# A change to a kernel

A Trainium2 kernel in Tile for eight cores. Each change is traced through the code before it is run; then its result is given, and at the end why.

## The inputs

From the reference program:

~~~python
kernel_name = 'mk_seq_preln_d1_jaxref_r8_c281ae'
~~~

The reference program's inputs, by name, type and shape, before any split over the cores:

~~~text
L0_attn_hidden_states: bfloat16 [16, 512, 128]
L0_attn_Wq: bfloat16 [128, 128]
L0_attn_bq: bfloat16 [128]
L0_attn_Wk: bfloat16 [128, 128]
L0_attn_bk: bfloat16 [128]
L0_attn_Wv: bfloat16 [128, 128]
L0_attn_bv: bfloat16 [128]
L0_attn_Wo: bfloat16 [128, 128]
L0_attn_bo: bfloat16 [128]
L0_attn_rel_bias: bfloat16 [32, 16]
L0_ffn_W1: bfloat16 [8, 128, 512]
L0_ffn_b1: bfloat16 [8, 512]
L0_ffn_W2: bfloat16 [8, 512, 128]
L0_ffn_b2: bfloat16 [8, 128]
L0_ffn_Wg: bfloat16 [128, 8]
L0_ffn_bg: bfloat16 [8]
~~~

## The kernel

This version passes the check below. Lines that stand in the diff are not repeated here, as marked.

~~~python
import ml_dtypes
import numpy as np
from concourse import mybir
F32 = mybir.dt.float32
BF16 = mybir.dt.bfloat16
I32 = mybir.dt.int32
U32 = mybir.dt.uint32
ALU = mybir.AluOpType
ACT = mybir.ActivationFunctionType
P = 128
NB = 2
S = 512
D = 128
H = 16
HD = 8
E = 8
F = 512
KT = 4
G = 4
NBUCK = 32
BW = 188
WLEN = 320
# ... lines 23 to 28 stand in the diff
X = "L0_ffn_"
def input_shard_spec():
    return {"L0_attn_hidden_states": (("core_a", "core_b", "hbm"), None, None)}
def constants():
    ident = np.eye(P, dtype=np.float32)
    row = np.arange(P) % 32
    pos = np.arange(S)
    mk = np.zeros((P, S), np.float32)
    mq = np.zeros((P, S), np.float32)
    mk[row < 8] = 1.0
    mq[row < 8] = 1.0
    for m in range(3):
        for base in (8, 11):
# ... lines 42 to 48 stand in the diff
    cols[:, 2] = row == 14
    cols[:, 3] = (row >= 8) & (row < 14)
    onehot = np.zeros((P, WLEN), np.float32)
    for xx in range(WLEN):
        rp = max(xx - 127, 0)
        bk = max(i for i in range(NBUCK) if BUCKET_START[i] <= rp)
        onehot[bk, xx] += 1.0
# ... lines 56 to 62 stand in the diff
    x_in = ins[W + "hidden_states"]
    v, sc, pe, gp = nc.vector, nc.scalar, nc.tensor, nc.gpsimd
    cnp = constants()
    ctab = nc.inline_tensor(cnp, name="consts")
    from contextlib import ExitStack
    with ExitStack() as st:
        cp = st.enter_context(tc.sbuf_pool(name="cp", bufs=1))
        wk = st.enter_context(tc.sbuf_pool(name="wk", bufs=2))
# ... lines 71 to 163 stand in the diff
            y = wk.tile([P, n], F32, name="y" + nm)
# ... lines 165 to 171 stand in the diff
            return y
        def layernorm(src, dst, nm):
            st6 = wk.tile([P, KT, 6], F32, name="st" + nm)
            mv = wk.tile([P, KT, 2], F32, name="mv" + nm)
            for t in range(KT):
                v.bn_stats(out=st6[:, t, :], in_=src[:, t, :])
                v.bn_aggr(out=mv[:, t, :], in_=st6[:, t, :])
            y = rstd_of(mv[:, :, 1], KT, nm)
            for t in range(KT):
                v.tensor_scalar(out=dst[:, t, :], in0=src[:, t, :], scalar1=mv[:, t, 0:1], scalar2=y[:, t:t + 1],
                                op0=ALU.subtract, op1=ALU.mult)
        def transpose4(src, dst, add):
            tp = small.tile([P, KT, P], BF16, name="sm")
            for t in range(KT):
                pe.transpose(tp[:, t, :], src[:, t, :], ident)
            flat = tp[:].rearrange("p t q -> p (t q)")
            if add:
                v.tensor_scalar(out=dst, in0=flat, scalar1=add, scalar2=None, op0=ALU.add)
            else:
                v.tensor_copy(out=dst, in_=flat)
# ... lines 192 to 280 stand in the diff
            lg = wk.tile([P, KT, E], F32, name="lg")
            v.tensor_tensor(out=lg[:], in0=ps[:], in1=gconst[:].unsqueeze(1).to_broadcast([P, KT, E]), op=ALU.add)
            mx = wk.tile([P, KT, 8], F32, name="mx")
# ... lines 284 to 306 stand in the diff
            for t in range(KT):
                pe.transpose(tp[:, t, :], cbb[:, t, :], ident)
            cbT = wk.tile([E, KT, P], BF16, name="cbT")
            v.tensor_copy(out=cbT[:], in_=tp[:])
            ps2 = small.tile([P, KT, D], F32, name="sm")
            for t in range(KT):
# ... lines 313 to 412 stand in the diff
def rev(t, first, n):
    import concourse.bass as bass
    base = t[:, first * P + P - 1:first * P + P]
    ap = [list(base.ap[0])] + ([[P, n]] if n > 1 else []) + [[-1, P]]
    return bass.AP(tensor=base.tensor, offset=base.offset, ap=ap)
def bc(vec):
    return vec[:].unsqueeze(0).to_broadcast([P, vec.shape[0]])
def toep_ap(t, n):
    import concourse.bass as bass
    base = t[:, 0:n]
    return bass.AP(tensor=base.tensor, offset=base.offset, ap=[[1, P], [WLEN, H], [1, n]])
~~~

## The check

Each version is built for the chip and then run in the instruction-level simulator with its race detector on. The run must end, and the outputs must be finite and agree with the reference within bounds. A version can fail by a data race, a semaphore race, a deadlock, NaN or inf, wrong values, a read of memory that it has not written, or a refusal by the build. The simulator fills memory that was never written with NaN and refuses most reads of bytes that still belong to an earlier tile. Tile gives a tile its slot at its first write; tiles of one tag take their slots in the order in which the code first writes them, while other ready work may be reordered; a deadlock over slots is found when the kernel is built.

## Change 1, to the kernel above

~~~diff
--- before.py
+++ after.py
@@ -23,6 +23,7 @@
 BUCKET_START = [0, 1, 2, 3, 4, 5, 6, 7, 8, 9, 10, 11, 12, 13, 14, 15, 16, 18, 20, 21, 23, 25, 27, 30,
                 32, 35, 39, 42, 46, 50, 54, 59]
 KROWS = 15
+CW = P + 8 + WLEN + 2 * KT * E
 SCALE = float(1.0 / np.sqrt(HD))
 EPS = 1e-5
 W = "L0_attn_"
@@ -42,7 +43,6 @@
             mk[row == base + m] = (pos // P == m + 1).astype(np.float32)
             mq[row == base + m] = (pos < P * (m + 1)).astype(np.float32)
     mk[row == 14] = 1.0
-    neg = np.full((P, P), -1.0 / 128, np.float32)
     cols = np.zeros((P, 8), np.float32)
     cols[:, 0] = (row >= 8) & (row < 11)
     cols[:, 1] = (row >= 11) & (row < 14)
@@ -56,7 +56,7 @@
         onehot[NBUCK - 1, xx] -= 1.0
     iota = np.tile(np.arange(E, dtype=np.float32), (P, KT))
     half = np.tile(np.where(np.arange(E) % 2 == 0, 1.0, 0.5), (P, KT))
-    return np.concatenate([ident, mk, mq, neg, cols, onehot, iota, half], axis=1).astype(ml_dtypes.bfloat16)
+    return np.concatenate([ident, cols, onehot, iota, half, mk, mq], axis=1).astype(ml_dtypes.bfloat16)
 def kernel(tc, ins, outs):
     nc = tc.nc
     out = outs[0]
@@ -71,93 +71,106 @@
         big = st.enter_context(tc.psum_pool(name="big", bufs=3))
         small = st.enter_context(tc.psum_pool(name="small", bufs=2))
         dr = st.enter_context(tc.tile_pool(name="dr", bufs=1, space=nc_dram()))
+        cs = cp.tile([P, CW], BF16, name="cs")
+        masks = cp.tile([P, 2 * S], BF16, name="masks")
         x_sb = [cp.tile([P, KT, D], BF16, name=f"x{b}") for b in range(NB)]
-        for b in range(NB):
-            for hf in range(2):
-                eng = nc.sync if hf == 0 else nc.scalar
-                eng.dma_start(out=x_sb[b][:, 2 * hf:2 * hf + 2, :],
-                              in_=x_in[b].rearrange("(t p) d -> p t d", p=P)[:, 2 * hf:2 * hf + 2, :])
-        cs = cp.tile([P, cnp.shape[1]], BF16, name="cs")
-        nc.sync.dma_start(out=cs[:], in_=ctab[:, :])
-        o = 0
-        ident = cs[:, o:o + P]; o += P
-        mk = cs[:, o:o + S]; o += S
-        mq = cs[:, o:o + S]; o += S
-        neg = cs[:, o:o + P]; o += P
-        ccols = cs[:, o:o + 8]; o += 8
-        onehot = cs[0:NBUCK, o:o + WLEN]; o += WLEN
-        iota = cs[:, o:o + KT * E].rearrange("p (t e) -> p t e", e=E); o += KT * E
-        halfm = cs[:, o:o + KT * E].rearrange("p (t e) -> p t e", e=E)
+        x_pm = [cp.tile([P, KT, D], BF16, name=f"xp{b}") for b in range(NB)]
         rb = cp.tile([NBUCK, H], BF16, name="rb")
-        nc.scalar.dma_start(out=rb[:], in_=ins[W + "rel_bias"][:, :])
         wqk = cp.tile([P, 2, D], BF16, name="wqk")
-        nc.sync.dma_start(out=wqk[:, 0, :], in_=ins[W + "Wq"][:, :])
-        nc.scalar.dma_start(out=wqk[:, 1, :], in_=ins[W + "Wk"][:, :])
-        bqk = cp.tile([P, 2, G], BF16, name="bqk")
-        v.memset(bqk[:], 0.0)
-        for t, nm in enumerate(("bq", "bk")):
-            src = ins[W + nm][:].rearrange("(g i j) -> i j g", i=4, j=HD)
-            for i in range(4):
-                (nc.sync if t == 0 else nc.scalar).dma_start(out=bqk[32 * i:32 * i + HD, t, :], in_=src[i])
+        bqk8 = cp.tile([8, 32], BF16, name="bqk8")
         wv = cp.tile([P, D], BF16, name="wv")
-        nc.sync.dma_start(out=wv[:], in_=ins[W + "Wv"][:, :])
         wo = cp.tile([P, D], BF16, name="wo")
-        nc.scalar.dma_start(out=wo[:], in_=ins[W + "Wo"][:, :])
         rows = cp.tile([P, 2, D], BF16, name="rows")
-        nc.sync.dma_start(out=rows[:, 0, :], in_=ins[W + "bv"][:].unsqueeze(0).partition_broadcast(P) if False else bc(ins[W + "bv"]))
-        nc.sync.dma_start(out=rows[:, 1, :], in_=bc(ins[W + "bo"]))
         bgr = cp.tile([P, E], BF16, name="bgr")
-        nc.sync.dma_start(out=bgr[:], in_=bc(ins[X + "bg"]))
         w1 = cp.tile([P, E, F], BF16, name="w1")
         w2 = cp.tile([P, E, KT, D], BF16, name="w2")
-        for q in range(4):
-            nc.sync.dma_start(out=w1[:, 2 * q:2 * q + 2, :],
-                              in_=ins[X + "W1"][2 * q:2 * q + 2].rearrange("e d f -> d e f"))
-            for e in (2 * q, 2 * q + 1):
-                nc.sync.dma_start(out=w2[:, e], in_=ins[X + "W2"][e].rearrange("(t p) d -> p t d", p=P))
         wg = cp.tile([P, E], BF16, name="wg")
-        nc.sync.dma_start(out=wg[:], in_=ins[X + "Wg"][:, :])
         b1 = cp.tile([E, F], BF16, name="b1")
-        nc.sync.dma_start(out=b1[:], in_=ins[X + "b1"][:, :])
         b2 = cp.tile([E, D], BF16, name="b2")
-        nc.sync.dma_start(out=b2[:], in_=ins[X + "b2"][:, :])
+        def load_x(b, hf, eng):
+            eng.dma_start(out=x_sb[b][:, 2 * hf:2 * hf + 2, :],
+                          in_=x_in[b].rearrange("(t p) d -> p t d", p=P)[:, 2 * hf:2 * hf + 2, :])
+        load_x(0, 0, nc.sync)
+        load_x(0, 1, nc.scalar)
+        nc.sync.dma_start(out=cs[:], in_=ctab[:, 0:CW])
+        nc.scalar.dma_start(out=rb[:], in_=ins[W + "rel_bias"][:, :])
+        nc.scalar.dma_start(out=wqk[:, 0, :], in_=ins[W + "Wq"][:, :])
+        nc.scalar.dma_start(out=wqk[:, 1, :], in_=ins[W + "Wk"][:, :])
+        nc.sync.dma_start(out=bqk8[0:4, :], in_=ins[W + "bq"][:].rearrange("(g i) -> g i", g=G))
+        nc.sync.dma_start(out=bqk8[4:8, :], in_=ins[W + "bk"][:].rearrange("(g i) -> g i", g=G))
+        nc.sync.dma_start(out=masks[:], in_=ctab[:, CW:CW + 2 * S])
+        ident = cs[:, 0:P]
+        ccols = cs[:, P:P + 8]
+        onehot = cs[0:NBUCK, P + 8:P + 8 + WLEN]
+        o = P + 8 + WLEN
+        iota = cs[:, o:o + KT * E].rearrange("p (t e) -> p t e", e=E)
+        halfm = cs[:, o + KT * E:o + 2 * KT * E].rearrange("p (t e) -> p t e", e=E)
+        mk = masks[:, 0:S]
+        mq = masks[:, S:2 * S]
         sc.preload_act_table_set("exp_and_others")
         wpad = cp.tile([P, 2, G, P], BF16, name="wpad")
         gp.memset(wpad[:], 0.0)
+        neg = cp.tile([P, P], BF16, name="neg")
+        gp.memset(neg[:], -1.0 / 128)
+        bpad = cp.tile([8, 4, 32], BF16, name="bpad")
+        gp.memset(bpad[:], 0.0)
+        va = [cp.tile([P, KT, H, HD + 1], BF16, name=f"va{b}") for b in range(NB)]
+        for b in range(NB):
+            gp.memset(va[b][:, :, :, HD:HD + 1], 1.0)
+        rbx = cp.tile([NBUCK, G, 4, 32], BF16, name="rbx")
+        gp.tensor_copy(out=rbx[:], in_=rb[:].rearrange("b (g i) -> b g i", g=G).unsqueeze(3).to_broadcast([NBUCK, G, 4, 32]))
         for t in range(2):
             gp.tensor_copy(out=wpad[:, t].rearrange("p g (i r) -> p g i r", r=32)[:, :, :, 0:HD],
                            in_=wqk[:, t].rearrange("p (g i j) -> p g i j", g=G, i=4))
-        wps = small.tile([H, WLEN], F32, name="sm")
-        pe.matmul(wps[:], lhsT=rb[:], rhs=onehot, start=True, stop=True)
-        wexp = cp.tile([H, WLEN], BF16, name="wexp")
-        sc.activation(wexp[:], wps[:], ACT.Exp, scale=8.0)
-        wdr = dr.tile([H, WLEN], BF16, name="wdr")
-        nc.sync.dma_start(out=wdr[:], in_=wexp[:])
+        gp.tensor_copy(out=bpad[:, :, 0:HD], in_=bqk8[:].rearrange("a (i j) -> a i j", j=HD))
         eb = cp.tile([P, H, BW], BF16, name="eb")
-        toep = toep_ap(wdr, BW)
-        for q in range(2):
-            nc.sync.dma_start(out=eb[:, 8 * q:8 * q + 8, :], in_=toep[:, 8 * q:8 * q + 8, :])
-        rbx = cp.tile([NBUCK, G, 4, 32], BF16, name="rbx")
-        v.tensor_copy(out=rbx[:], in_=rb[:].rearrange("b (g i) -> b g i", g=G).unsqueeze(3).to_broadcast([NBUCK, G, 4, 32]))
-        rps = small.tile([P, G, NBUCK], F32, name="sm")
-        for g in range(G):
-            pe.matmul(rps[:, g, :], lhsT=rbx[:, g].rearrange("b i r -> b (i r)"), rhs=ident[0:NBUCK, 0:NBUCK], start=True, stop=True)
         cvec = cp.tile([P, 2, G], F32, name="cvec")
-        cc = cp.tile([P, G], F32, name="cc")
-        cl = cp.tile([P, G], F32, name="cl")
-        chi = cp.tile([P, G], BF16, name="chi")
-        r0 = cp.tile([P, G], F32, name="r0")
-        v.tensor_copy(out=r0[:], in_=rps[:, :, NBUCK - 1])
-        v.tensor_tensor(out=cc[:], in0=rps[:, :, 0], in1=r0[:], op=ALU.subtract)
-        v.tensor_scalar(out=cc[:], in0=cc[:], scalar1=8.0 / SCALE, scalar2=None, op0=ALU.mult)
-        v.tensor_copy(out=chi[:], in_=cc[:])
-        v.tensor_tensor(out=cl[:], in0=cc[:], in1=chi[:], op=ALU.subtract)
-        ccf = cp.tile([P, 8], F32, name="ccf")
-        v.tensor_copy(out=ccf[:], in_=ccols)
-        v.scalar_tensor_tensor(out=cvec[:, 1, :], in0=chi[:], scalar=ccf[:, 0:1], in1=bqk[:, 1, :], op0=ALU.mult, op1=ALU.add)
-        v.scalar_tensor_tensor(out=cvec[:, 1, :], in0=cl[:], scalar=ccf[:, 1:2], in1=cvec[:, 1, :], op0=ALU.mult, op1=ALU.add)
-        v.tensor_scalar(out=cvec[:, 1, :], in0=cvec[:, 1, :], scalar1=ccf[:, 2:3], scalar2=None, op0=ALU.add)
-        v.tensor_scalar(out=cvec[:, 0, :], in0=bqk[:, 0, :], scalar1=ccf[:, 3:4], scalar2=None, op0=ALU.add)
+        def relbias():
+            wps = small.tile([H, WLEN], F32, name="sm")
+            pe.matmul(wps[:], lhsT=rb[:], rhs=onehot, start=True, stop=True)
+            wexp = cp.tile([H, WLEN], BF16, name="wexp")
+            sc.activation(wexp[:], wps[:], ACT.Exp, scale=8.0)
+            wdr = dr.tile([H, WLEN], BF16, name="wdr")
+            nc.scalar.dma_start(out=wdr[:], in_=wexp[:])
+            for q in range(4):
+                (nc.sync if q % 2 else nc.scalar).dma_start(out=eb[:, 4 * q:4 * q + 4, :], in_=toep_ap(wdr, BW)[:, 4 * q:4 * q + 4, :])
+        def columns():
+            rps = small.tile([P, G, NBUCK], F32, name="sm")
+            for g in range(G):
+                pe.matmul(rps[:, g, :], lhsT=rbx[:, g].rearrange("b i r -> b (i r)"), rhs=ident[0:NBUCK, 0:NBUCK], start=True, stop=True)
+            bps = small.tile([P, 2, G], F32, name="sm")
+            pe.matmul(bps[:].rearrange("p t g -> p (t g)"), lhsT=bpad[:].rearrange("a i r -> a (i r)"), rhs=ident[0:8, 0:8], start=True, stop=True)
+            ccf = cp.tile([P, 8], F32, name="ccf")
+            v.tensor_copy(out=ccf[:], in_=ccols)
+            cc = cp.tile([P, G], F32, name="cc")
+            r31 = cp.tile([P, G], F32, name="r31")
+            chi = cp.tile([P, G], BF16, name="chi")
+            cl = cp.tile([P, G], F32, name="cl")
+            v.tensor_scalar(out=r31[:], in0=rps[:, :, NBUCK - 1], scalar1=8.0 / SCALE, scalar2=None, op0=ALU.mult)
+            v.tensor_scalar(out=cvec[:, 0, :], in0=bps[:, 0, :], scalar1=ccf[:, 3:4], scalar2=None, op0=ALU.add)
+            v.scalar_tensor_tensor(out=cc[:], in0=rps[:, :, 0], scalar=8.0 / SCALE, in1=r31[:], op0=ALU.mult, op1=ALU.subtract)
+            v.tensor_scalar(out=cvec[:, 1, :], in0=bps[:, 1, :], scalar1=ccf[:, 2:3], scalar2=None, op0=ALU.add)
+            v.tensor_copy(out=chi[:], in_=cc[:])
+            v.tensor_tensor(out=cl[:], in0=cc[:], in1=chi[:], op=ALU.subtract)
+            v.scalar_tensor_tensor(out=cvec[:, 1, :], in0=chi[:], scalar=ccf[:, 0:1], in1=cvec[:, 1, :], op0=ALU.mult, op1=ALU.add)
+            v.scalar_tensor_tensor(out=cvec[:, 1, :], in0=cl[:], scalar=ccf[:, 1:2], in1=cvec[:, 1, :], op0=ALU.mult, op1=ALU.add)
+        def loads2():
+            nc.sync.dma_start(out=wv[:], in_=ins[W + "Wv"][:, :])
+            nc.sync.dma_start(out=rows[:, 0, :], in_=bc(ins[W + "bv"]))
+            load_x(1, 0, nc.sync)
+            load_x(1, 1, nc.sync)
+            nc.sync.dma_start(out=wo[:], in_=ins[W + "Wo"][:, :])
+            for q in range(4):
+                nc.sync.dma_start(out=w1[:, 2 * q:2 * q + 2, :], in_=ins[X + "W1"][2 * q:2 * q + 2].rearrange("e d f -> d e f"))
+            nc.sync.dma_start(out=b1[:], in_=ins[X + "b1"][:, :])
+            nc.sync.dma_start(out=rows[:, 1, :], in_=bc(ins[W + "bo"]))
+            for b in range(NB):
+                nc.sync.dma_start(out=x_pm[b][:], in_=x_in[b].rearrange("(p t) d -> p t d", t=KT))
+            nc.sync.dma_start(out=wg[:], in_=ins[X + "Wg"][:, :])
+            nc.sync.dma_start(out=bgr[:], in_=bc(ins[X + "bg"]))
+            nc.sync.dma_start(out=b2[:], in_=ins[X + "b2"][:, :])
+            for e in (1, 3, 5, 7, 0, 2, 4, 6):
+                nc.sync.dma_start(out=w2[:, e], in_=ins[X + "W2"][e].rearrange("(t p) d -> p t d", p=P))
         def rstd_of(var, n, nm):
             ve = wk.tile([P, n], F32, name="ve" + nm)
             v.tensor_scalar(out=ve[:], in0=var, scalar1=EPS, scalar2=None, op0=ALU.add)
@@ -165,7 +178,7 @@
             t = wk.tile([P, n], F32, name="t" + nm)
             v.tensor_scalar(out=y[:].bitcast(I32), in0=ve[:].bitcast(I32), scalar1=-0.5, scalar2=float(0x5f3759df),
                             op0=ALU.mult, op1=ALU.add)
-            for _ in range(3):
+            for _ in range(2):
                 v.tensor_tensor(out=t[:], in0=y[:], in1=y[:], op=ALU.mult)
                 v.scalar_tensor_tensor(out=t[:], in0=t[:], scalar=-0.5, in1=ve[:], op0=ALU.mult, op1=ALU.mult)
                 v.scalar_tensor_tensor(out=y[:], in0=t[:], scalar=1.5, in1=y[:], op0=ALU.add, op1=ALU.mult)
@@ -192,89 +205,88 @@
         xT = [cp.tile([P, S], BF16, name=f"xT{b}") for b in range(NB)]
         qa = [[cp.tile([P, S], BF16, name=f"qa{b}{g}") for g in range(G)] for b in range(NB)]
         ka = [[cp.tile([P, S], BF16, name=f"ka{b}{g}") for g in range(G)] for b in range(NB)]
-        va = [cp.tile([P, KT, H, HD + 1], BF16, name=f"va{b}") for b in range(NB)]
-        for b in range(NB):
-            gp.memset(va[b][:, :, :, HD:HD + 1], 1.0)
         def ln1(b):
             xh = wk.tile([P, KT, D], BF16, name="xh")
             layernorm(x_sb[b], xh, "a")
             transpose4(xh, xT[b][:], None)
-        def qk(b, g):
-            ps = big.tile([P, 2, S], F32, name="bg")
-            pe.matmul(ps[:, 0, :], lhsT=wpad[:, 0, g, :], rhs=xT[b][:], start=True, stop=True)
-            pe.matmul(ps[:, 1, :], lhsT=wpad[:, 1, g, :], rhs=rev(xT[b], 0, KT), start=True, stop=True)
-            v.scalar_tensor_tensor(out=qa[b][g][:], in0=mq, scalar=cvec[:, 0, g:g + 1], in1=ps[:, 0, :], op0=ALU.mult, op1=ALU.add)
-            v.scalar_tensor_tensor(out=ka[b][g][:], in0=mk, scalar=cvec[:, 1, g:g + 1], in1=ps[:, 1, :], op0=ALU.mult, op1=ALU.add)
+        def qk(b, g, t):
+            ps = small.tile([P, S], F32, name="sm")
+            pe.matmul(ps[:], lhsT=wpad[:, t, g, :], rhs=xT[b][:] if t == 0 else rev(xT[b], 0, KT), start=True, stop=True)
+            dst, m = ((qa, mq), (ka, mk))[t]
+            v.scalar_tensor_tensor(out=dst[b][g][:], in0=m, scalar=cvec[:, t, g:g + 1], in1=ps[:], op0=ALU.mult, op1=ALU.add)
+        xrev = [cp.tile([P, S], BF16, name=f"xr{b}") for b in range(NB)]
+        def vrev(b):
+            gp.tensor_copy(out=xrev[b][:].rearrange("p (t k) -> p t k", k=P), in_=rev(xT[b], 0, KT))
         def vproj(b):
-            xr = wk.tile([P, S], BF16, name="xr")
-            gp.tensor_copy(out=xr[:].rearrange("p (t k) -> p t k", k=P), in_=rev(xT[b], 0, KT))
             ps = small.tile([P, KT, D], F32, name="sm")
             for t in range(KT):
-                pe.matmul(ps[:, t, :], lhsT=xr[:, t * P:(t + 1) * P], rhs=wv[:], start=True, stop=True)
-            bvb = rows[:, 0, :].rearrange("p (h j) -> p h j", j=HD)
+                pe.matmul(ps[:, t, :], lhsT=xrev[b][:, t * P:(t + 1) * P], rhs=wv[:], start=True, stop=True)
             for t in range(KT):
                 v.tensor_tensor(out=va[b][:, t, :, 0:HD], in0=ps[:, t, :].rearrange("p (h j) -> p h j", j=HD),
-                                in1=bvb, op=ALU.add)
+                                in1=rows[:, 0, :].rearrange("p (h j) -> p h j", j=HD), op=ALU.add)
         ctx = [cp.tile([P, KT, D], BF16, name=f"ctx{b}") for b in range(NB)]
         ptiles = {}
-        def scores(b, g, kt):
-            if kt == 0:
-                ptiles[b, g] = wk.tile([P, KT, 4, S], BF16, name="pt")
+        spsum = {}
+        def score_mm(b, g, kt, pr):
+            if kt == 0 and pr == 0:
+                ptiles[b, g] = wk.tile([P, KT, 4, S], BF16, name="pt", bufs=3)
+            ps = big.tile([P, 2, S], F32, name="bg")
+            spsum[b, g, kt, pr] = ps
+            for j in range(2):
+                i = 2 * pr + j
+                pe.matmul(ps[:, j, :], lhsT=ka[b][g][32 * i:32 * i + KROWS, kt * P:(kt + 1) * P],
+                          rhs=qa[b][g][32 * i:32 * i + KROWS, :], start=True, stop=True)
+        def score_exp(b, g, kt, pr):
             pt = ptiles[b, g]
-            for pr in range(2):
-                ps = big.tile([P, 2, S], F32, name="bg")
-                for j in range(2):
-                    i = 2 * pr + j
-                    pe.matmul(ps[:, j, :], lhsT=ka[b][g][32 * i:32 * i + KROWS, kt * P:(kt + 1) * P],
-                              rhs=qa[b][g][32 * i:32 * i + KROWS, :], start=True, stop=True)
-                sc.activation(pt[:, kt, 2 * pr:2 * pr + 2, :], ps[:], ACT.Exp, scale=SCALE)
-            w = min(BW, S - kt * P)
-            band = pt[:, kt, :, kt * P:kt * P + w]
-            gp.tensor_tensor(out=band, in0=band, in1=eb[:, 4 * g:4 * g + 4, 0:w], op=ALU.mult)
-        def pv(b, g):
-            pt = ptiles.pop((b, g))
-            ps = small.tile([P, KT, 4, HD + 1], F32, name="sm")
-            for qt in range(KT):
-                for i in range(4):
-                    for kt in range(KT):
-                        pe.matmul(ps[:, qt, i, :], lhsT=pt[:, kt, i, qt * P:(qt + 1) * P], rhs=va[b][:, kt, 4 * g + i, :],
-                                  start=(kt == 0), stop=(kt == KT - 1))
-            rec = wk.tile([P, KT, 4, 1], F32, name="rec")
-            v.reciprocal(out=rec[:], in_=ps[:, :, :, HD:HD + 1])
-            v.tensor_tensor(out=ctx[b][:, :, 32 * g:32 * g + 32].rearrange("p t (i j) -> p t i j", j=HD),
-                            in0=ps[:, :, :, 0:HD], in1=rec[:].to_broadcast([P, KT, 4, HD]), op=ALU.mult)
+            sc.activation(pt[:, kt, 2 * pr:2 * pr + 2, :], spsum.pop((b, g, kt, pr))[:], ACT.Exp, scale=SCALE)
+            if pr == 1:
+                w = min(BW, S - kt * P)
+                band = pt[:, kt, :, kt * P:kt * P + w]
+                gp.tensor_tensor(out=band, in0=band, in1=eb[:, 4 * g:4 * g + 4, 0:w], op=ALU.mult)
+        def pv(b, g, qt):
+            pt = ptiles[b, g]
+            ps = small.tile([P, 4, HD + 1], F32, name="sm")
+            for i in range(4):
+                for kt in range(KT):
+                    pe.matmul(ps[:, i, :], lhsT=pt[:, kt, i, qt * P:(qt + 1) * P], rhs=va[b][:, kt, 4 * g + i, :],
+                              start=(kt == 0), stop=(kt == KT - 1))
+            rec = wk.tile([P, 4, 1], F32, name="rec")
+            v.reciprocal(out=rec[:], in_=ps[:, :, HD:HD + 1])
+            v.tensor_tensor(out=ctx[b][:, qt, 32 * g:32 * g + 32].rearrange("p (i j) -> p i j", j=HD),
+                            in0=ps[:, :, 0:HD], in1=rec[:].to_broadcast([P, 4, HD]), op=ALU.mult)
         xb = [cp.tile([P, KT, D], F32, name=f"xb{b}") for b in range(NB)]
-        for b in range(NB):
-            gp.tensor_tensor(out=xb[b][:], in0=x_sb[b][:], in1=rows[:, 1:2, :].to_broadcast([P, KT, D]), op=ALU.add)
         xT2 = [cp.tile([P, S], BF16, name=f"xTT{b}") for b in range(NB)]
         comb = [cp.tile([P, KT, E], F32, name=f"comb{b}") for b in range(NB)]
         combh = [cp.tile([P, KT, E], F32, name=f"combh{b}") for b in range(NB)]
         acc = [cp.tile([P, KT, D], F32, name=f"acc{b}") for b in range(NB)]
         ob = [cp.tile([P, KT, D], BF16, name=f"ob{b}") for b in range(NB)]
         sel = cp.tile([E, E, P], BF16, name="sel")
-        gp.tensor_scalar(out=sel[:], in0=ident[0:E, 0:E].unsqueeze(2).to_broadcast([E, E, P]), scalar1=1.0 / 128, scalar2=None, op0=ALU.mult)
+        gconst = cp.tile([P, E], F32, name="gconst")
+        def pool_consts():
+            gp.tensor_scalar(out=sel[:], in0=ident[0:E, 0:E].unsqueeze(2).to_broadcast([E, E, P]), scalar1=1.0 / 128, scalar2=None, op0=ALU.mult)
+            for b in range(NB):
+                gp.tensor_tensor(out=xb[b][:], in0=x_pm[b][:], in1=rows[:, 1:2, :].to_broadcast([P, KT, D]), op=ALU.add)
         def w1fix(e):
             ps = small.tile([P, F], F32, name="sm")
-            pe.matmul(ps[:], lhsT=neg, rhs=w1[:, e, :], start=True, stop=False)
+            pe.matmul(ps[:], lhsT=neg[:], rhs=w1[:, e, :], start=True, stop=False)
             pe.matmul(ps[:], lhsT=sel[:, e, :], rhs=b1[:], start=False, stop=True)
             v.tensor_tensor(out=w1[:, e, :], in0=w1[:, e, :], in1=ps[:], op=ALU.add)
-        gconst = cp.tile([P, E], F32, name="gconst")
         def gatefix():
             ps = small.tile([P, E], F32, name="sm")
-            pe.matmul(ps[:], lhsT=neg, rhs=wg[:], start=True, stop=True)
+            pe.matmul(ps[:], lhsT=neg[:], rhs=wg[:], start=True, stop=True)
             v.scalar_tensor_tensor(out=gconst[:], in0=ps[:], scalar=128.0, in1=bgr[:], op0=ALU.mult, op1=ALU.add)
-        def post_attn(b):
+        def post1(b):
             cT = wk.tile([P, S], BF16, name="cT")
             transpose4(ctx[b], cT[:], None)
             ps = small.tile([P, KT, D], F32, name="sm")
             for t in range(KT):
-                pe.matmul(ps[:, t, :], lhsT=cT[:, t * P:(t + 1) * P], rhs=wo[:], start=True, stop=True)
-            x1 = acc[b]
-            v.tensor_tensor(out=x1[:], in0=ps[:], in1=xb[b][:], op=ALU.add)
+                pe.matmul(ps[:, t, :], lhsT=cT[:].rearrange("p (q t) -> p t q", t=KT)[:, t, :], rhs=wo[:], start=True, stop=True)
+            v.tensor_tensor(out=acc[b][:], in0=ps[:], in1=xb[b][:], op=ALU.add)
+        def post2(b):
             xh = wk.tile([P, KT, D], BF16, name="xh")
-            layernorm(x1, xh, "b")
+            layernorm(acc[b], xh, "b")
             transpose4(xh, xT2[b][:], 1.0)
-        def gate(b):
+        def gate1(b):
             ps = small.tile([P, KT, E], F32, name="sm")
             for t in range(KT):
                 pe.matmul(ps[:, t, :], lhsT=xT2[b][:, t * P:(t + 1) * P], rhs=wg[:], start=True, stop=True)
@@ -284,23 +296,26 @@
             ix = wk.tile([P, KT, 8], U32, name="ix")
             for t in range(KT):
                 v.max(out=mx[:, t, :], in_=lg[:, t, :])
-                v.max_index(out=ix[:, t, :], in_max=mx[:, t, :], in_values=lg[:, t, :])
-            ixf = wk.tile([P, KT, 2], F32, name="ixf")
-            v.tensor_copy(out=ixf[:], in_=ix[:, :, 0:2])
             df = wk.tile([P, KT], F32, name="df")
             v.tensor_tensor(out=df[:], in0=mx[:, :, 0], in1=mx[:, :, 1], op=ALU.subtract)
             th = wk.tile([P, KT], F32, name="th")
             sc.activation(th[:], df[:], ACT.Tanh, scale=0.5)
+            for t in range(KT):
+                v.max_index(out=ix[:, t, :], in_max=mx[:, t, :], in_values=lg[:, t, :])
+            ixf = wk.tile([P, KT, 2], F32, name="ixf")
+            v.tensor_copy(out=ixf[:], in_=ix[:, :, 0:2])
             ww = wk.tile([P, KT, 2], F32, name="ww")
             v.tensor_scalar(out=ww[:, :, 0], in0=th[:], scalar1=0.5, scalar2=0.5, op0=ALU.mult, op1=ALU.add)
             v.tensor_scalar(out=ww[:, :, 1], in0=th[:], scalar1=-0.5, scalar2=0.5, op0=ALU.mult, op1=ALU.add)
             tmp = wk.tile([P, KT, E], F32, name="tmp")
+            dsts = (comb[b], tmp)
             for k in range(2):
-                dst = comb[b] if k == 0 else tmp
-                v.tensor_tensor(out=dst[:], in0=iota, in1=ixf[:, :, k:k + 1].to_broadcast([P, KT, E]), op=ALU.is_equal)
-                v.tensor_tensor(out=dst[:], in0=dst[:], in1=ww[:, :, k:k + 1].to_broadcast([P, KT, E]), op=ALU.mult)
+                v.tensor_tensor(out=dsts[k][:], in0=iota, in1=ixf[:, :, k:k + 1].to_broadcast([P, KT, E]), op=ALU.is_equal)
+            for k in range(2):
+                v.tensor_tensor(out=dsts[k][:], in0=dsts[k][:], in1=ww[:, :, k:k + 1].to_broadcast([P, KT, E]), op=ALU.mult)
             v.tensor_tensor(out=comb[b][:], in0=comb[b][:], in1=tmp[:], op=ALU.add)
             v.tensor_tensor(out=combh[b][:], in0=comb[b][:], in1=halfm, op=ALU.mult)
+        def gate2(b):
             cbb = wk.tile([P, KT, E], BF16, name="cbb")
             v.tensor_copy(out=cbb[:], in_=comb[b][:])
             tp = small.tile([E, KT, P], BF16, name="sm")
@@ -313,100 +328,140 @@
                 pe.matmul(ps2[:, t, :], lhsT=cbT[:, t, :], rhs=b2[:], start=True, stop=True)
             v.tensor_tensor(out=acc[b][:], in0=acc[b][:], in1=ps2[:], op=ALU.add)
         atile = {}
-        def ffn1(b, e, fp):
-            if fp == 0:
-                atile[b, e] = wk.tile([P, KT, S], BF16, name="at", bufs=3)
-            a = atile[b, e]
-            ps = big.tile([P, 2, S], F32, name="bg")
-            for j in range(2):
-                f = 2 * fp + j
-                pe.matmul(ps[:, j, :], lhsT=w1[:, e, f * P:(f + 1) * P], rhs=xT2[b][:], start=True, stop=True)
-            dst = a[:, 2 * fp:2 * fp + 2, :]
+        hps = {}
+        def ffn_mm(b, t0, nt, e, c):
+            n = 8 // nt
+            if c == 0:
+                atile[b, t0, e] = wk.tile([P, KT, nt * P], BF16, name="at", bufs=4)
+            ps = big.tile([P, n, nt * P], F32, name="bg")
+            hps[b, t0, e, c] = ps
+            for j in range(n):
+                f = n * c + j
+                pe.matmul(ps[:, j, :], lhsT=w1[:, e, f * P:(f + 1) * P], rhs=xT2[b][:, t0 * P:(t0 + nt) * P], start=True, stop=True)
+        def ffn_act(b, t0, nt, e, c):
+            n = 8 // nt
+            a = atile[b, t0, e]
+            ps = hps.pop((b, t0, e, c))
+            dst = a[:, n * c:n * c + n, :]
             if e % 2 == 0:
                 sc.activation(dst, ps[:], ACT.Gelu)
             else:
-                th = wk.tile([P, 2, S], BF16, name="tanh")
+                th = wk.tile([P, n, nt * P], BF16, name="tanh")
                 sc.activation(th[:], ps[:], ACT.Tanh, scale=0.5)
                 v.scalar_tensor_tensor(out=dst, in0=th[:], scalar=1.0, in1=ps[:], op0=ALU.add, op1=ALU.mult)
-        def ffn2(b, e, last):
-            a = atile.pop((b, e))
-            ps = small.tile([P, KT, D], F32, name="sm")
-            for t in range(KT):
+        def ffn_out(b, t0, nt, e, last):
+            a = atile.pop((b, t0, e))
+            ps = small.tile([P, nt, D], F32, name="sm")
+            for t in range(nt):
                 for f in range(KT):
                     pe.matmul(ps[:, t, :], lhsT=a[:, f, t * P:(t + 1) * P], rhs=w2[:, e, f, :], start=(f == 0), stop=(f == KT - 1))
-            for t in range(KT):
-                v.scalar_tensor_tensor(out=(ob if last else acc)[b][:, t, :], in0=ps[:, t, :], scalar=combh[b][:, t, e:e + 1],
-                                       in1=acc[b][:, t, :], op0=ALU.mult, op1=ALU.add)
-        every = [cp.tile([P, 8, KT, D], BF16, name=f"every{b}") for b in range(NB)]
-        def send(b):
-            with tc.collective(replica_groups=[list(range(8))], shared_outs=[every[b][:]], sems=1) as ccx:
+            for t in range(nt):
+                v.scalar_tensor_tensor(out=(ob if last else acc)[b][:, t0 + t, :], in0=ps[:, t, :], scalar=combh[b][:, t0 + t, e:e + 1],
+                                       in1=acc[b][:, t0 + t, :], op0=ALU.mult, op1=ALU.add)
+        every = {}
+        def send(b, t0, nt):
+            ev = cp.tile([P, 8, nt, D], BF16, name=f"every{b}{t0}")
+            with tc.collective(replica_groups=[list(range(8))], shared_outs=[ev[:]], sems=1) as ccx:
                 (recv,) = ccx.sems
-                inc = ccx.remote_dma_broadcast_einops(every[b][:].rearrange("p r t d -> p r (t d)"), ob[b][:].rearrange("p t d -> p (t d)"),
+                inc = ccx.remote_dma_broadcast_einops(ev[:].rearrange("p r t d -> p r (t d)"),
+                                                      ob[b][:, t0:t0 + nt, :].rearrange("p t d -> p (t d)"),
                                                       remote_sem=recv, repeat="R p f -> S p R f")
-                ccx.wait_inc(recv, inc, acquire=[every[b][:]])
-            dst = out[:, :, :].rearrange("(r b) (t p) d -> b p r t d", b=NB, p=P)
-            for r in range(8):
-                (nc.sync if r % 2 else nc.scalar).dma_start(out=dst[b][:, r], in_=every[b][:, r])
-        ln1(0)
-        qk(0, 0)
-        vproj(0)
-        steps = []
-        for g in range(G):
-            for kt in range(KT):
-                scores(0, g, kt)
-                if kt == 0:
-                    if g:
-                        pv(0, g - 1)
-                    if g < 3:
-                        qk(0, g + 1)
-                if g == 1 and kt == 2:
-                    ln1(1)
-                if g == 2 and kt == 1:
-                    gatefix()
-                if g >= 2 and kt >= 0:
-                    w1fix((g - 2) * 4 + kt)
-        qk(1, 0)
-        vproj(1)
-        pieces = []
-        for e in (1, 3, 5, 7):
-            pieces += [lambda e=e: ffn1(0, e, 0), lambda e=e: (ffn1(0, e, 1), ffn2(0, e, False))]
-        n = 0
-        for g in range(G):
-            for kt in range(KT):
-                scores(1, g, kt)
-                if kt == 0:
-                    if g:
-                        pv(1, g - 1)
-                    else:
-                        pv(0, 3)
-                        post_attn(0)
-                    if g < 3:
-                        qk(1, g + 1)
-                if g == 0 and kt == 2:
-                    gate(0)
-                if g >= 1 and pieces and (g * 4 + kt) % 3 != 0:
-                    pieces.pop(0)()
-        pv(1, 3)
-        while pieces:
-            pieces.pop(0)()
-        ffn1(0, 0, 0)
-        ffn1(0, 0, 1)
-        post_attn(1)
-        ffn2(0, 0, False)
-        ffn1(0, 2, 0)
-        ffn1(0, 2, 1)
-        gate(1)
-        ffn2(0, 2, False)
-        for e in (4, 6):
-            ffn1(0, e, 0)
-            ffn1(0, e, 1)
-            ffn2(0, e, e == 6)
-        send(0)
-        for e in range(E):
-            ffn1(1, e, 0)
-            ffn1(1, e, 1)
-            ffn2(1, e, e == E - 1)
-        send(1)
+                ccx.wait_inc(recv, inc, acquire=[ev[:]])
+            dst = out[:, :, :].rearrange("(r b) (p t) d -> b p r t d", b=NB, t=KT)
+            for q in range(2):
+                (nc.sync if q else nc.scalar).dma_start(out=dst[b][:, 4 * q:4 * q + 4, t0:t0 + nt, :], in_=ev[:, 4 * q:4 * q + 4])
+        ET = mybir.EngineType
+        with tc.manual_schedule(engines={ET.PE, ET.Activation, ET.DVE, ET.Pool}):
+            relbias()
+            ln1(0)
+            columns()
+            loads2()
+            qk(0, 0, 0)
+            qk(0, 0, 1)
+            vrev(0)
+            pool_consts()
+            q = []
+            extras = {}
+            def at(k, *fns):
+                extras.setdefault(k, []).extend(fns)
+            def unit(b, g):
+                return 32 * b + 8 * g
+            for b in range(NB):
+                for g in range(G):
+                    for kt in range(KT):
+                        for pr in range(2):
+                            q.append((lambda b=b, g=g, kt=kt, pr=pr: score_mm(b, g, kt, pr),
+                                      lambda b=b, g=g, kt=kt, pr=pr: score_exp(b, g, kt, pr)))
+            at(1, lambda: vproj(0))
+            for b in range(NB):
+                for g in range(G):
+                    u = unit(b, g)
+                    if (b, g) != (1, 3):
+                        nb, ng = (b, g + 1) if g < 3 else (b + 1, 0)
+                        at(u + 3, lambda nb=nb, ng=ng: qk(nb, ng, 0))
+                        at(u + 4, lambda nb=nb, ng=ng: qk(nb, ng, 1))
+                    for qt in range(KT):
+                        if (b, g) != (1, 3):
+                            at(min(63, u + 8 + 2 + 2 * qt), lambda b=b, g=g, qt=qt: pv(b, g, qt))
+            at(9, lambda: ln1(1))
+            at(12, lambda: vrev(1))
+            at(21, lambda: vproj(1))
+            at(22, gatefix)
+            for e in range(E):
+                at(14 + 2 * e + 1, lambda e=e: w1fix(e))
+            at(32 + 9, lambda: post1(0))
+            at(32 + 11, lambda: post2(0))
+            at(32 + 13, lambda: gate1(0))
+            at(32 + 15, lambda: gate2(0))
+            place = 32 + 14
+            ins_at = {}
+            k = place
+            for e in (1, 3, 5, 7):
+                for c in range(2):
+                    ins_at[k] = (e, c)
+                    k += 2
+            full = []
+            for n, it in enumerate(q):
+                full.append((n, it))
+                if n in ins_at:
+                    e, c = ins_at[n]
+                    post = [lambda e=e: ffn_out(0, 0, KT, e, False)] if c == 1 else []
+                    full.append((None, (lambda e=e, c=c: ffn_mm(0, 0, KT, e, c), lambda e=e, c=c: ffn_act(0, 0, KT, e, c), post)))
+            tail = []
+            for e in (0, 2, 4, 6):
+                for c in range(2):
+                    post = [lambda e=e: ffn_out(0, 0, KT, e, e == 6)] if c == 1 else []
+                    if e == 6 and c == 1:
+                        post.append(lambda: send(0, 0, KT))
+                    tail.append((lambda e=e, c=c: ffn_mm(0, 0, KT, e, c), lambda e=e, c=c: ffn_act(0, 0, KT, e, c), post))
+            for t0 in (0, 2):
+                for e in (1, 3, 5, 7, 0, 2, 4, 6):
+                    post = [lambda e=e, t0=t0: ffn_out(1, t0, 2, e, e == 6)]
+                    if e == 6:
+                        post.append(lambda t0=t0: send(1, t0, 2))
+                    tail.append((lambda e=e, t0=t0: ffn_mm(1, t0, 2, e, 0), lambda e=e, t0=t0: ffn_act(1, t0, 2, e, 0), post))
+            tail_extra = {0: [lambda: pv(1, 3, 0), lambda: pv(1, 3, 1)], 1: [lambda: pv(1, 3, 2), lambda: pv(1, 3, 3)],
+                          2: [lambda: post1(1)], 4: [lambda: post2(1)], 5: [lambda: gate1(1)], 7: [lambda: gate2(1)]}
+            full += [(("t", n), it) for n, it in enumerate(tail)]
+            LA = 2
+            pend = []
+            for k in range(len(full) + LA + 1):
+                if k < len(full):
+                    full[k][1][0]()
+                if k >= LA and k - LA < len(full):
+                    key, it = full[k - LA]
+                    it[1]()
+                    if isinstance(key, int):
+                        for f in extras.get(key, ()):
+                            f()
+                    elif key is not None:
+                        for f in tail_extra.get(key[1], ()):
+                            f()
+                    for f in pend:
+                        f()
+                    pend = it[2] if len(it) > 2 else []
+            for f in pend:
+                f()
 def nc_dram():
     import concourse.bass as bass
     return bass.MemoryType.DRAM
~~~

### Trace

1. Hunks in order.
- `CW = P + 8 + WLEN + 2 * KT * E`; `neg` leaves the constants; concat becomes ident, cols, onehot, iota, half, mk, mq.
- Loads: `cs` splits into `cs`/`masks`; new `x_pm`, `bqk8`, `bpad`, on-chip `neg`; `relbias`, `columns`, `loads2` become functions.
- `rstd_of` drops to 2 iterations.
- `qk` moves from tag "bg" to "sm"; `xrev` replaces `xr`; scores split into `score_mm`/`score_exp`; "pt" gets bufs=3; `pv` runs per qt; `post1` uses strided `cT`.
- Gate is reordered and split in two.
- FFN splits into mm/act/out with `nt` 4 or 2; there are three sends; the output is viewed as `(p t)`.
- `tc.manual_schedule` covers PE, Activation, DVE and Pool, with lookahead LA = 2.

2. Constant columns. CW = 128+8+320+64 = 520. ident 0..127, cols 128..135, onehot 136..455, iota 456..487, half 488..519, then mk 520..1031 and mq 1032..1543. `cs` takes `ctab[:, 0:CW]`; `masks` takes `CW:CW + 2 * S`, with mk first. Every view agrees.

3. Bias column. Is the matmul the same as the old 32-partition scatter? `bqk8` rows 0..3 hold bq as [g, 32], rows 4..7 hold bk. `bpad[a, i, 0:8]` receives j over zeros, the memset preceding the copy on Pool. The product with `ident[0:8, 0:8]` gives out[32i+j, n] = bpad[n, 32i+j], n = 4t+g, which is `bps[:, t, g]`. Rows 8..31 of each block are zero as before. `cc` = rps0·k − rps31·k equals the old difference times k. Its `in0` is PSUM and `r31` is SBUF, so each VectorE instruction has one PSUM tensor input, as the Trainium skill's PSUM page requires.

4. First writes before reads, in emission order. `rb`, `wqk`, `bqk8`, `masks` and x_sb[0] are loaded before use. `loads2()` comes after `ln1(0)` and `columns()`, which read nothing from it. `vproj(0)` (wv, rows), `pool_consts` (x_pm, rows) and `ln1(1)` (x_sb[1]) all come later. `w1fix` reads `sel` after `pool_consts`. va's ones column is set by Pool before any pv.

5. Lookahead against the big pool. Trip k issues mm(k), then act(k−2). For k = 3 the fourth "bg" tile needs tile 0, whose exp was emitted in trip 2. In general mm(k) needs tile k−3, consumed in trip k−1, including `v.scalar_tensor_tensor` for odd experts. Three slots suffice. The banks are 3×2 for big plus 2×1 for small, eight in all.

6. Do qa/ka exist before their scores? mm of item 8 is issued in trip 8, with extras through key 5 done; `qk(0,1,*)` is at keys 3 and 4. In the middle, (1,0) starts at item 32 and its qk sits at 27 and 28; xT[1] comes from key 9. Last, (1,3) starts at item 56 with qk at 51 and 52. The full order there is 52, ffn, 53, 54, ffn, 55, 56, so processing has reached item 54.

7. pt with three slots. Tile (0,0) is read by pv at keys 10, 12, 14, 16; the fourth tile is first written at item 24. Tile (1,2) first writes at 48 and needs (0,3), whose pv end at 40. (1,3) at 56 needs (1,0), ending at 48. pv(1,2) runs at 58, 60, 62, 63; pv(1,3) at tail items 0 and 1, after exp 63. No slot waits on a later instruction.

8. small with two slots and in-order engines. `columns` holds rps and bps together; they take the slots of wps (read by the Exp) and ln1's tp (read by the copy), both emitted earlier. Every other function emits a tile's readers before the next tile, except nothing longer-lived is visible. `gate2` uses tp, then ps2. All waits point backwards in emission order, so no cycle forms among the four ordered engines.

9. FFN for batch 0. `ffn_mm(0,0,KT,1,0)` sits after item 46 at full index 47. `post2(0)` at key 43 runs in trip 45, before that read of xT2[0]. `gate1(0)` at 45 writes combh before the first `ffn_out`. ins keys 46..60 cover 1, 3, 5, 7 with c = 0, 1. The tail covers 0, 2, 4, 6; ob is written at e == 6, all experts counted once.

10. FFN for batch 1. Tail items 0..7 belong to batch 0; item 8 reads xT2[1] in a trip where tail extras through 5 have run; `post2(1)` is at 4, `gate1(1)` at 5, `gate2(1)` at 7. With nt = 2, n = 4: `ps` is [P,4,256] fp32, 4 KiB, two outputs per bank. Each is one matmul group, so a later first_mm clearing the bank's bits disturbs no open sum. One c fills all four f blocks.

11. Row order. Does `(p t)` match everywhere? cT column is 128·qt + partition = natural s. `"p (q t) -> p t q"` picks s = 4q+t onto output partition q. `xb` uses x_pm with row 4p+t, and the output view uses `(p t)`. The whole later path is tokenwise, so the orders agree. Attention still uses the `(t p)` x_sb.

12. pend. A post runs after the next item's act; the final posts run after the loop, so send(1,2,2) is issued. Batch 0's send follows its e == 6 output in the same list.

13. Sends and ACT. The output DMA on `nc.scalar` stalls ACT until peers' data arrives. Each core issues its broadcast before that wait, and the data it sends comes from earlier DVE work; no cross-core cycle shows. Three distinct `every` tiles avoid reuse of bytes. How `tc.collective` behaves inside a manual schedule is not printed.

14. `relbias`: toep index reaches 127+187 = 314 < 320 per head, inside wdr. The wdr write and eb reads sit on different queues. The Trainium skill's DMA page says a dependent DMA must wait on the first's completion semaphore. wdr is a Tile tile accessed under its own tensor, so that wait is generated from the access.

15. Precision. The seed's roughly 3.4% error becomes about 2e-3, then about 5e-6 after two Newton steps, far below bf16.

16. Space: pt is 3×16 KiB, at 4×4 KiB, and the three every tiles 16 KiB. With cp the total is near 160 KiB, clear of 208 KiB.

17. Weighing. No printed line yields a fault. The riskiest new access is the lookahead read of xT2[0] by the inserted FFN, closed by `at(32 + 11, lambda: post2(0))` preceding full index 47. The residual risk is the collective under the manual order. The forecast is a pass.

Verdict before the run: it passes the check (chance of passing: 79 in 100).

### Result

The version passed the check.

## Why change 1 passed

A near version produced NaN or inf:

~~~text
concourse.bass_interp.WorkerFailure: Worker process crashed during simulation: 1 (exit code 1), 2 (exit code 1), 3 (exit code 1), 4 (exit code 1), 5 (exit code 1), 6 (exit code 1), 7 (exit code 1), 8 (exit code 1)
Worker 1 raised bass_rust.NonfiniteError: sm_1583 has 4096 nan elements, 6.25%
(The other workers' errors are in this exception's `raised`, and on stderr.)
~~~

From that version to this one:

~~~diff
--- before.py
+++ after.py
@@ -403,5 +403,5 @@
                     for qt in range(KT):
                         if (b, g) != (1, 3):
-                            at(u + 8 + 2 + 2 * qt, lambda b=b, g=g, qt=qt: pv(b, g, qt))
+                            at(min(63, u + 8 + 2 + 2 * qt), lambda b=b, g=g, qt=qt: pv(b, g, qt))
             at(9, lambda: ln1(1))
             at(12, lambda: vrev(1))
~~~

The easiest place to break was the emission of `pv(1, 2, 3)`. Extras run only through `extras.get(key, ())`, and integer keys come from `enumerate(q)`: 2·4·4·2 = 64 items, keys 0 to 63. For (1, 2), `unit` gives 48, so unclamped keys are 58, 60, 62 and 64. Key 64 is never looked up, and nothing checks for leftovers.

`min(63, u + 8 + 2 + 2 * qt)` moves that call to key 63, after all of (1, 2)'s exps (items 48 to 55) and before `post1(1)` at tail item 2. So every slice of `ctx[1]` is written before `transpose4(ctx[b], cT[:], None)` reads it.

In the near version `ctx[1][:, 3, 64:96]` has no writer, and the simulator fills unwritten memory with NaN. The message fits: 32 columns × 128 rows = 4096 elements, and `tp`, `[P, KT, P]`, has 65536, of which 4096 is 6.25%. It names only `sm_1583`, so that this is the transpose's tile in `post1(1)` is likely rather than shown. The rule comes from the code: a call keyed past the last item is never emitted, so no dependency tracking sees it.

On a chip. No chip run of this version is shown, and a pass in the simulator leaves that open.

The trace in hindsight. The forecast was right. Step 7 came closest: it recounted `pv(1,2) runs at 58, 60, 62, 63`, but used this for pt slots and never asked what a key of 64 would do. Step 17 named another access, the inserted read of xT2[0], as the riskiest. One sentence of step 14 is false: the wdr write is on `nc.scalar`, and `(nc.sync if q % 2 else nc.scalar)` puts the eb reads for q = 0 and 2 on that same queue, so only q = 1 and 3 use another. The conclusion stands, since a shared queue does not order the dependent read and the wait is needed either way. The pass settles, in the build and the simulator, step 13's doubt about the collective under `tc.manual_schedule` and step 8's ordering of the small slots. Step 13 rested on builder behaviour that is not printed.

To carry over. When work is deferred into a table keyed by loop position, compute the largest key for the last unit and compare it with the last key the loop looks up; a call beyond it vanishes and leaves its output slice unwritten.
